# A change to a kernel

A Trainium2 kernel in raw Bass. Each change is traced through the code before it is run; then its result is given, and at the end why.

## The inputs

From the reference program:

~~~python
kernel_name = 'mk_prb_d2_jaxref_r8_d1cbe7'
~~~

The reference program's inputs, by name, type and shape:

~~~text
L0_attn_tokens: float32 [8, 512, 128]
L0_attn_wq: float32 [8, 128, 64]
L0_attn_wk: float32 [8, 128, 64]
L0_attn_wv: float32 [8, 128, 64]
L0_attn_wo: float32 [8, 64, 128]
L0_attn_w_lr: float32 [128, 2]
L0_attn_w_target: float32 [128, 128]
L0_attn_w_gates: float32 [128, 8]
L0_attn_rms_w: float32 [128]
L0_ffn_gate_w: float32 [16, 128]
L0_ffn_gate_bias: float32 [16]
L0_ffn_w1: float32 [16, 64, 128]
L0_ffn_w2: float32 [16, 128, 64]
L0_ffn_w3: float32 [16, 64, 128]
L0_ffn_ws1: float32 [64, 128]
L0_ffn_ws2: float32 [128, 64]
L0_ffn_ws3: float32 [64, 128]
L1_attn_Wq: float32 [128, 128]
L1_attn_Wk: float32 [128, 128]
L1_attn_Wv: float32 [128, 128]
L1_attn_Wo: float32 [128, 128]
L1_ffn_Wqkv: float32 [6, 128, 3072]
L1_ffn_q_scale: float32 [6, 64]
L1_ffn_k_scale: float32 [6, 64]
L1_ffn_Wo: float32 [6, 1024, 128]
L1_ffn_ln_g: float32 [6, 128]
L1_ffn_ln_b: float32 [6, 128]
L1_ffn_W1: float32 [6, 128, 682]
L1_ffn_b1: float32 [6, 682]
L1_ffn_W2: float32 [6, 341, 128]
L1_ffn_b2: float32 [6, 128]
~~~

## The kernel

This version passes the check below. Parts that the changes do not touch are left out, as marked.

~~~python
from contextlib import ExitStack
import numpy as np
import concourse.bass as bass
from concourse import mybir
F32 = mybir.dt.float32
BF16 = mybir.dt.bfloat16
ALU = mybir.AluOpType
ACT = mybir.ActivationFunctionType
AX = mybir.AxisListType
P = 128
D = 128
B, N = 8, 512
T = N // P
NEG = -1.0e30
BANKS, BANK = 8, 512
H0, E0 = 8, 64
PAIRS0 = H0 * E0 // P
EXPERTS, INTER, GROUPS, TOPK, TOPG = 16, 64, 4, 4, 2
CH0 = EXPERTS * INTER // P
H1, E1 = 16, 8
HG = 4
DEPTH, HL, EL, WIN = 6, 16, 64, 32
INNER = HL * EL
PAIRSL = INNER // P
DI = int(D * 4 * 2 / 3)
CW = [114, 114, 113]
QK_SCALE = 8.0
LN_EXP = "natural_log_exp_and_others"
TINY = 2.0 ** 24
LN_TINY_HALF = 12.0 * float(np.log(2.0))
class Steps:
    def __init__(self, sem, keys, past=()):
        self.sem, self.keys, self.past = sem, list(keys), set(past)
        self.at = {k: n + 1 for n, k in enumerate(self.keys)}
        self.n = len(self.keys)
        assert len(self.at) == self.n
        self.sent = 0
    def prime(self, eng):
        if self.n:
            eng.sem_inc(self.sem, self.n)
    def value(self, it, key):
        return (it + 1) * self.n + self.at[key]
    def before(self, it, key):
        return it * self.n + self.at[key]
    def wait(self, eng, it, key):
        if key not in self.past:
            eng.wait_ge(self.sem, self.value(it, key))
    def wait_before(self, eng, it, key):
        if key not in self.past:
            eng.wait_ge(self.sem, self.before(it, key))
    def done(self, ins, key):
        assert self.keys[self.sent % self.n] == key, (key, self.keys[self.sent % self.n])
        self.sent += 1
        ins.then_inc(self.sem, 1)
def settle(eng, passed):
    eng.sem_inc(passed, 1)
class Ring:
    def __init__(self, filled, slots, banks=BANKS):
        self.steps = Steps(filled, [key for key, _ in slots])
        self.banks = banks
        self.index = {key: n for n, (key, _) in enumerate(slots)}
        self.readers = [r for _, r in slots]
    def bank(self, key):
        return self.index[key] % self.banks
    def take(self, pe, it, key):
        n = self.index[key]
        if n >= self.banks:
            for steps, k in self.readers[n - self.banks]:
                steps.wait(pe, it, k)
        else:
            last = max(m for m in range(len(self.readers)) if m % self.banks == n % self.banks)
            for steps, k in self.readers[last]:
                steps.wait_before(pe, it, k)
        return self.bank(key)
    def full(self, eng, it, key):
        self.steps.wait(eng, it, key)
        return self.bank(key)
class Chain:
    def __init__(self, eng, sem, n):
        self.eng, self.sem, self.n, self.sent = eng, sem, n, 0
    def link(self, it, ins):
        ins.then_inc(self.sem, 1)
        self.sent += 1
        self.eng.wait_ge(self.sem, it * self.n + self.sent)
    def end(self):
        assert self.sent == self.n, self.sent
        self.sent = 0
def units_of(heads):
    return [(h, i) for h in range(heads) for i in range(T)]
TURN_LAG, PV_LAG = 4, 6
PROBS, PROBTS = 6, 3
SUMS = 8
# ... lines 93 to 101 left out
SCORE_HEADS = [(0, 3), (3, 6), (6, 9), (9, 12), (12, 14), (14, 16)]
def project(t):
    return [("qk", t, j) for j in range(4)] + [("v", t, j) for j in range(2)]
def turn(t):
    return [("t", t, j) for j in range(4)]
def score(t):
    return [("s", t, g) for g in range(len(SCORE_HEADS))]
def turn_probs(t):
    return [("pt", t, k) for k in range(4)] + ([("pp", t)] if t else [])
def output(t):
    return [("o", t, n) for n in range(2)]
def hidden_chunks():
    return [(a, c) for c in range(3) for a in ("gate", "up")]
BODY = (project(0) + turn_probs(3) + project(1) + output(3) + turn(0) + [("y",)] + score(0)
        + project(2) + turn(1) + [("xt",)] + turn_probs(0) + score(1) + output(0)
        + project(3) + turn(2) + [("xn",)] + turn_probs(1) + score(2) + output(1) + hidden_chunks()
        + turn(3) + turn_probs(2) + score(3) + output(2) + [("y2",)])
TAIL = turn_probs(3) + output(3) + [("y",), ("xt",), ("xn",)] + hidden_chunks() + [("y2",)]
TRIPS = DEPTH * B
class Shared:
    def __init__(self, nc, ctx):
        def sb(name, shape, dt=F32):
            return ctx.enter_context(nc.sbuf_tensor(name, shape, dt))
        self.ident = sb("ident", [P, P])
        self.identb = sb("identb", [P, P], BF16)
        self.maskc = sb("maskc", [P, P], BF16)
        self.maskw = sb("maskw", [P, WIN + P], BF16)
        self.eps5 = sb("eps5", [P, 1])
        self.epst = sb("epst", [P, 1])
        self.lnt = sb("lnt", [P, 1])
        self.state = sb("state", [P, B + 1, N + 1])
        self.psum = [ctx.enter_context(nc.psum_tensor(f"psum{b}", [P, BANK], F32)) for b in range(BANKS)]
def pass0(nc, io, sh, ctx):
    ident, identb, maskc, state, psum = sh.ident, sh.identb, sh.maskc, sh.state, sh.psum
    eps5, epst = sh.eps5, sh.epst
    def sb(name, shape, dt=F32):
        return ctx.enter_context(nc.sbuf_tensor(name, shape, dt))
    def sem(name):
        return ctx.enter_context(nc.semaphore(name))
    def steps(name, keys):
        return Steps(sem(name), keys)
    GR = H0 + EXPERTS
# ... lines 144 to 155 left out
    x, xn, tn = (sb(n, [P, T, D]) for n in ("x", "xn", "tn"))
# ... lines 157 to 186 left out
    maxed = steps("maxed", units)
    turned_v = steps("turned_v", [u for u in units if u[1] % 2 == 0])
    inverted = steps("inverted", units)
    moved = steps("moved", ["tT", "sig", "comb", "x1", "sum"])
    gated = steps("gated", range(CH0 + 1))
    rooted = steps("rooted", ["rstd", "rrms", "rstd1"])
# ... lines 193 to 196 left out
    exped = steps("exped", units)
    turned_s = steps("turned_s", [u for u in units if u[1] % 2 == 1])
# ... lines 199 to 220 left out
    ring = Ring(sem("filled"), slots, BANKS - 2)
# ... lines 222 to 224 left out
    def chunk(c):
        return P if c < CH0 else INTER
# ... lines 227 to 229 left out
    ALL_LOADED = 16 * (len(loads) + 7)
    ALL_MADE = 9
    with nc.Block() as block:
        @block.sync
        def _(sp):
            for dst, name in loads:
                sp.dma_start(dst[tuple(slice(None) for _ in dst.shape)], io[name]).then_inc(const_loaded, 16)
            sp.dma_start(wgr[:, 0:H0], io["wgates"]).then_inc(const_loaded, 16)
            sp.dma_start(wgr[:, H0:GR], io["wroute"]).then_inc(const_loaded, 16)
            sp.dma_start(gbias[:, :], io["gbias"].partition_broadcast(P)).then_inc(const_loaded, 16)
            sp.dma_start(tie16[:, :, :], io["tie16"].partition_broadcast(P)).then_inc(const_loaded, 16)
            sp.dma_start(tie4[:, :, :], io["tie4"].partition_broadcast(P)).then_inc(const_loaded, 16)
            sp.dma_start(w2[:, 0:CH0, :], io["w2"]).then_inc(const_loaded, 16)
            sp.dma_start(w2[0:INTER, CH0, :], io["ws2"]).then_inc(const_loaded, 16)
            sp.sem_inc(stored, 16)
            with sp.Fori(0, B) as it:
                moved.wait_before(sp, it, "x1")
                settle(sp, passed)
                sp.dma_start(x[:, :, :], io["x"][bass.ds(it, 1)].rearrange("s (t p) d -> p (s t) d", p=P)
                             ).then_inc(x_loaded, 16)
                moved.wait(sp, it, "sum")
                settle(sp, passed)
                sp.dma_start(io["sums"][bass.ds(it, 1)].rearrange("s (t p) d -> p (s t) d", p=P), sumout[:, :, :]
                             ).then_inc(stored, 16)
            sp.wait_ge(stored, 16 * B + 16)
        @block.gpsimd
        def _(pool):
            for dst, value in ((eps5[:, :], 1e-5), (epst[:, :], float(np.finfo(np.float32).eps)),
                               (sh.lnt[:, :], LN_TINY_HALF), (qz[:, :, :], 0.0),
                               (v1z[:, :, :, :], 0.0), (state[:, :, :], 0.0)):
                nc.gpsimd.memset(dst, value).then_inc(const_made, 1)
            pool.wait_ge(const_loaded, ALL_LOADED)
            nc.gpsimd.tensor_copy(identb[:, :], ident[:, :]).then_inc(const_made, 1)
            nc.gpsimd.tensor_copy(maskc[:, :], maskc_f[:, :]).then_inc(const_made, 1)
            nc.gpsimd.tensor_copy(sh.maskw[:, :], maskw_f[:, :]).then_inc(const_made, 1)
            scaled.prime(pool)
            def causal(it, tag, heads):
                for n, (h, i) in enumerate(units_of(heads)):
                    p = prob[:, n % PROBS, 0:(i + 1) * P]
                    inverted.wait(pool, it, (tag, n))
                    settle(pool, passed)
                    r = rsum[:, n % SUMS:n % SUMS + 1]
                    if tag == "a":
                        ins = nc.gpsimd.tensor_scalar(p, p, r, sig[:, i, h:h + 1], ALU.mult, ALU.mult)
                    else:
                        ins = nc.gpsimd.tensor_scalar(p, p, r, None, ALU.mult)
                    scaled.done(ins, (tag, n))
            with pool.Fori(0, B) as it:
                moved.wait(pool, it, "sig")
                causal(it, "a", H0)
                causal(it, "b", H1)
# ... lines 281 to 286 left out
            def take(it, key):
                return psum[ring.take(pe, it, key)]
            def turn4(it, key, src):
                ps = take(it, key)
                for t in range(T):
                    last = nc.tensor.transpose(ps[:, t * P:(t + 1) * P], src(t), ident[:, :])
                ring.steps.done(last, key)
            def product(it, key, lhsT, rhs, m=P):
                ps = take(it, key)
                ring.steps.done(nc.tensor.matmul(ps[0:m, :], lhsT, rhs, start=True, stop=True), key)
# ... lines 297 to 406 left out
            def full(it, key):
                return psum[ring.full(act, it, key)]
            def rsqrt(it, key, out, tmp, src, scale, eps):
                chain.link(it, nc.scalar.activation(tmp, src, ACT.Ln, bias=eps[:, 0:1], scale=scale))
                rooted.done(nc.scalar.activation(out, tmp, ACT.Exp, scale=-0.5), key)
            def copy(it, key, dst, src=None, scale=1.0):
                ps = full(it, key)
                copied.done(nc.scalar.activation(dst, ps[:, :] if src is None else src(ps), ACT.Copy, scale=scale),
                            key if key not in names else names[key])
            names = {"xt": "xnT", "x1t": "x1T"}
            def spread_head(it, h):
                spread.done(nc.scalar.activation(qz1[:, h % HG, :], qT1[:, :], ACT.Copy, scale=headmask[:, h:h + 1]), h)
# ... lines 419 to 483 left out
        def _(dve):
# ... lines 485 to 489 left out
            V = nc.vector
            def full(it, key):
                return psum[ring.full(dve, it, key)]
# ... lines 493 to 521 left out
            def gates(it):
                copied.wait(dve, it, "gr")
                chain.link(it, V.tensor_scalar(sig[:, :, :], egr[:, :, :], 1.0, None, ALU.add))
                moved.done(V.reciprocal(sig[:, :, :], sig[:, :, :]), "sig")
# ... lines 526 to 601 left out
                moved.done(V.tensor_tensor(sumout[:, :, :], ps[:, :].rearrange("p (t d) -> p t d", t=T), x1[:, :, :],
                                           ALU.add), "sum")
                chain.end()
def pass1(nc, io, sh, ctx):
    buf = Buffers(nc, ctx)
    transformer(nc, io, sh, buf, ctx, BODY)
    transformer(nc, io, sh, buf, ctx, TAIL)
WK = WIN + P
class Buffers:
    def __init__(self, nc, ctx):
        def sb(name, shape, dt=F32):
            return ctx.enter_context(nc.sbuf_tensor(name, shape, dt))
        self.wqkv, self.wol = sb("wqkv", [P, 3 * INNER]), sb("wol", [P, PAIRSL, D])
        self.w1l, self.w2l = sb("w1l", [P, 2 * DI]), sb("w2l", [P, 3, D])
        self.b1l = sb("b1l", [P, 2, 3])
        self.lng, self.lnb, self.b2l = sb("lng", [P, 1]), sb("lnb", [P, 1]), sb("b2l", [P, 1])
        self.qks = sb("qks", [P, 2, EL])
        self.rot = sb("rot", [P, 4, T, EL])
        self.rots = sb("rots", [P, 4, T, EL])
        self.xw = sb("xw", [P, N + 1])
        self.xm = sb("xm", [P, N + 1])
        self.sq = sb("sq", [P, 2, BANK])
        self.ss, self.ssc = sb("ss", [P, 2 * HL]), sb("ssc", [P, 2, 2 * HL])
        self.lns, self.rn = sb("lns", [P, 2 * HL]), sb("rn", [P, 2, 2 * HL])
        self.cosd, self.sind = sb("cosd", [P, 2, 4, BANK]), sb("sind", [P, 2, 4, BANK])
        self.qk = sb("qk", [P, 4, BANK])
        self.qzl = sb("qzl", [P, 2, HL, P])
        self.kTl = sb("kTl", [P, PAIRSL, N])
        self.vl = sb("vl", [P, T, INNER])
        self.negmaxl = sb("negmaxl", [P, 2, HL])
        self.probl = sb("probl", [P, 2, HL, WK])
        self.pT = sb("pT", [P, HL, P])
        self.pP = sb("pP", [P, HL, WIN])
        self.suml, self.rs = sb("suml", [P, 2, HL]), sb("rs", [P, 2, HL])
        self.oTl = sb("oTl", [P, PAIRSL, N])
        self.stats, self.mv = sb("statsl", [P, T, 6]), sb("mvl", [P, T, 2])
        self.lnv, self.rstd = sb("lnvl", [P, T]), sb("rstdl", [P, T])
        self.x2, self.x2T = sb("x2", [P, T, D]), sb("x2T", [P, N])
        self.gel, self.hf = sb("gel", [P, 2, N]), sb("hf", [P, 3, N])
        self.qkv_loaded, self.o_loaded, self.ffn_loaded, self.rot_loaded, self.made = (
            ctx.enter_context(nc.semaphore(n)) for n in ("qkv_loaded", "o_loaded", "ffn_loaded", "rot_loaded", "made"))
def transformer(nc, io, sh, buf, ctx, order):
    last_part = order is TAIL
    ident, identb, maskw, state, psum = sh.ident, sh.identb, sh.maskw, sh.state, sh.psum
    wqkv, wol, w1l, w2l, b1l, lng, lnb, b2l = buf.wqkv, buf.wol, buf.w1l, buf.w2l, buf.b1l, buf.lng, buf.lnb, buf.b2l
    qks, rot, rots, xw, xm, sq, ss, ssc = buf.qks, buf.rot, buf.rots, buf.xw, buf.xm, buf.sq, buf.ss, buf.ssc
    lns, rn, cosd, sind, qk, qzl, kTl, vl = buf.lns, buf.rn, buf.cosd, buf.sind, buf.qk, buf.qzl, buf.kTl, buf.vl
    negmaxl, probl, pT, pP, suml, rs, oTl, stats = buf.negmaxl, buf.probl, buf.pT, buf.pP, buf.suml, buf.rs, buf.oTl, buf.stats
    mv, lnv, rstd, x2, x2T, gel, hf, qkv_loaded = buf.mv, buf.lnv, buf.rstd, buf.x2, buf.x2T, buf.gel, buf.hf, buf.qkv_loaded
    o_loaded, ffn_loaded, rot_loaded, made = buf.o_loaded, buf.ffn_loaded, buf.rot_loaded, buf.made
    def sem(name):
        return ctx.enter_context(nc.semaphore(name + ("_tail" if last_part else "")))
    def steps(name, keys, rest=lambda key: False):
        if not last_part:
            return Steps(sem(name), keys)
        return Steps(sem(name), [k for k in keys if rest(k)], [k for k in keys if not rest(k)])
    every, of_last = (lambda key: True), (lambda key: key[0] == T - 1)
    pieces = [(t, j) for t in range(T) for j in range(4)]
    groups = [(t, g) for t in range(T) for g in range(len(SCORE_HEADS))]
    fetched = steps("fetched", ["xw"])
    scaled = sem("scaled")
    summed_rot = steps("summed_rot", pieces)
    rotated = steps("rotated", pieces)
    weighed = steps("weighed", groups)
    parts = steps("parts", pieces)
    summed = steps("summed", pieces)
    clamped = steps("clamped", range(T))
    maxed = steps("maxedl", groups)
    weigh_order = [T - 1, *range(T - 1)]
    turned_v = steps("turned_vl", [(t, k) for t in weigh_order for k in (0, 2)], of_last)
    inverted = steps("invertedl", groups)
    mid = steps("mid", ["xm"], every)
    ffn = steps("ffn", ["var", "x2", "x2T"], every)
    hidden = steps("hidden", range(3), every)
    left = steps("left", ["state"], every)
    squared = steps("squared", pieces)
    vcopied = steps("vcopied", [(t, j) for t in range(T) for j in range(2)])
    rooted = steps("rootedl", [0, 1, 2, "ffn", 3], lambda key: key == "ffn")
    tcopied = steps("tcopied", pieces)
    exped = steps("expedl", groups)
    turned_s = steps("turned_sl", [(t, k) for t in weigh_order for k in ([1, 3] + (["pp"] if t else []))], of_last)
    ocopied = steps("ocopied", [(t, j) for t in weigh_order for j in range(2)], of_last)
    gelued = steps("gelued", range(3), every)
    link, rlink, passed = sem("linkl"), sem("rlinkl"), sem("passedl")
    def readers(key):
        kind, at = key[0], key[1:]
        if kind == "qk":
            return [(squared, at)]
        if kind == "v":
            return [(vcopied, at)]
        if kind == "t":
            return [(tcopied, at)]
        if kind == "s":
            return [(exped, at)]
        if kind == "pt":
            return [(turned_s if at[1] % 2 else turned_v, at)]
        if kind == "pp":
            return [(turned_s, (at[0], "pp"))]
        if kind == "o":
            return [(ocopied, at)]
        if kind == "y":
            return [(mid, "xm")]
        if kind == "xt":
            return [(ffn, "x2")]
        if kind == "xn":
            return [(ffn, "x2T")]
        if kind == "gate":
            return [(gelued, at[0])]
        if kind == "up":
            return [(hidden, at[0])]
        return [(left, "state")]
    ring = Ring(sem("filledl"), [(key, readers(key)) for key in order])
    def wait_scored(steps, eng, it, t, key):
        if t == T - 1:
            steps.wait_before(eng, it, key)
        else:
            steps.wait(eng, it, key)
    rest_at = lambda l, s: bass.ds((s + B - 1) % B + 1 - (l * B + s + TRIPS - 1) // TRIPS, 1)
    rest_loads = lambda l, s: (l * B + s + B - 1) // B + 1
    def keys0(t):
        return (t * P - WIN, 0) if t else (0, WIN)
    with nc.Block() as block:
        @block.sync
        def _(sp):
            def load_output(layer):
                sp.dma_start(wol[:, :, :], io["wol"][layer].rearrange("l (c p) d -> p (l c) d", p=P)).then_inc(o_loaded, 16)
            def load_ffn(layer):
                sp.dma_start(w1l[:, :], io["w1l"][layer].rearrange("l p n -> p (l n)")).then_inc(ffn_loaded, 16)
                for dst, name in ((lng, "lng"), (lnb, "lnb"), (b2l, "b2l")):
                    sp.dma_start(dst[:, :], io[name][layer].rearrange("l p -> p l")).then_inc(ffn_loaded, 16)
                at = 0
                for c, m in enumerate(CW):
                    sp.dma_start(w2l[0:m, c, :], io["w2l"][layer][:, at:at + m, :].rearrange("l p d -> p (l d)")
                                 ).then_inc(ffn_loaded, 16)
                    for a in range(2):
                        sp.dma_start(b1l[0:m, a, c:c + 1], io["b1l"][layer][:, a * DI + at:a * DI + at + m]
                                     .rearrange("l p -> p l")).then_inc(ffn_loaded, 16)
                    at += m
            if last_part:
                return
            sp.dma_start(rot[:, :, :, :], io["rot"]).then_inc(rot_loaded, 16)
            load_output(slice(0, 1))
            load_ffn(slice(0, 1))
            with sp.Fori(0, DEPTH) as l:
                it = l * B
                one = bass.ds(l, 1)
                ring.steps.wait_before(sp, it, ("v", T - 1, 1))
                settle(sp, passed)
                sp.dma_start(wqkv[:, :], io["wqkv"][one].rearrange("l p n -> p (l n)")).then_inc(qkv_loaded, 16)
                sp.wait_ge(scaled, l * 4 + 4)
                settle(sp, passed)
                sp.dma_start(qks[:, 0, :], io["qs"][one].to_broadcast([P, EL])).then_inc(qkv_loaded, 16)
                sp.dma_start(qks[:, 1, :], io["ks"][one].to_broadcast([P, EL])).then_inc(qkv_loaded, 16)
                ring.steps.wait(sp, it, ("y",))
                settle(sp, passed)
                load_output(one)
                left.wait(sp, it, "state")
                settle(sp, passed)
                load_ffn(one)
        FFN_LOADS = 4 + 3 * 3
        @block.gpsimd
        def _(pool):
            if last_part:
                return
            for s in (summed_rot, rotated, weighed):
                s.prime(pool)
            pool.sem_inc(scaled, 4)
            nc.gpsimd.memset(qzl[:, :, :, :], 0.0).then_inc(made, 1)
            for dst in (xm[:, :], probl[:, 1, :, :], vl[:, T - 2:T, :], oTl[:, :, :]):
                nc.gpsimd.memset(dst, 0.0).then_inc(made, 1)
            nc.gpsimd.tensor_copy(xw[:, :], state[:, 0, :]).then_inc(fetched.sem, 1)
            pool.wait_ge(rot_loaded, 16)
            def work(it, s, key):
                kind, at = key[0], key[1:]
                if kind == "qk":
                    t, j = at
                    parts.wait(pool, it, at)
                    summed_rot.done(nc.gpsimd.tensor_tensor(cosd[:, t % 2, j, :], cosd[:, t % 2, j, :],
                                                            sind[:, t % 2, j, :], ALU.add), at)
                elif kind == "v" and at[1] == 1:
                    t = at[0]
                    rooted.wait(pool, it, t)
                    for j in range(4):
                        if t:
                            ring.steps.wait(pool, it, ("t", t - 1, j))
                        else:
                            ring.steps.wait_before(pool, it, ("t", T - 1, j))
                        summed_rot.wait(pool, it, (t, j))
                        rotated.done(nc.gpsimd.tensor_tensor(
                            qk[:, j, :].rearrange("p (h c) -> p h c", c=EL),
                            cosd[:, t % 2, j, :].rearrange("p (h c) -> p h c", c=EL),
                            rn[:, t % 2, 8 * j:8 * j + 8].unsqueeze(2).to_broadcast([P, 8, EL]), ALU.mult), (t, j))
                    if t == T - 1:
                        left.wait_before(pool, it, "state")
                        ring.steps.wait(pool, it, key)
                        settle(pool, passed)
                        fetched.done(nc.gpsimd.tensor_copy(
                            xw[:, :], state[:, bass.ds((s + 1) % B, 1), :].rearrange("p s n -> p (s n)")), "xw")
                elif kind == "s":
                    t, g = at
                    a, b = SCORE_HEADS[g]
                    _, c0 = keys0(t)
                    inverted.wait(pool, it, at)
                    p = probl[:, t % 2, a:b, c0:WK]
                    weighed.done(nc.gpsimd.tensor_tensor(
                        p, p, rs[:, t % 2, a:b].unsqueeze(2).to_broadcast([P, b - a, WK - c0]), ALU.mult), at)
            with pool.Fori(0, DEPTH) as l:
                pool.wait_ge(qkv_loaded, l * 48 + 48)
                parts.wait_before(pool, l * B, pieces[-1])
                for a in range(2):
                    scale = qks[:, a, :].rearrange("p (two c) -> p two c", two=2)
                    for b, own in ((2 * a, scale), (2 * a + 1, scale[:, ::-1, :])):
                        nc.gpsimd.tensor_tensor(
                            rots[:, b, :, :].rearrange("p t (two c) -> p t two c", two=2),
                            rot[:, b, :, :].rearrange("p t (two c) -> p t two c", two=2),
                            own.unsqueeze(1).to_broadcast([P, T, 2, EL // 2]), ALU.mult).then_inc(scaled, 1)
                with pool.Fori(0, B) as s:
                    it = l * B + s
                    for key in order:
                        work(it, s, key)
        @block.tensor
        def _(pe):
            ring.steps.prime(pe)
            pe.wait_ge(made, 5)
            def fill(it, l, s, key):
                ps = psum[ring.take(pe, it, key)]
                kind, at = key[0], key[1:]
                t = at[0] if at else 0
                if kind in ("qk", "v"):
                    col = (4 if kind == "v" else 0) * BANK + at[1] * BANK
                    last = nc.tensor.matmul(ps[:, :], xw[:, t * P:(t + 1) * P], wqkv[:, col:col + BANK],
                                            start=True, stop=True)
                elif kind == "t":
                    rotated.wait(pe, it, at)
                    for c in range(4):
                        last = nc.tensor.transpose(ps[:, c * P:(c + 1) * P], qk[:, at[1], c * P:(c + 1) * P], ident[:, :])
                elif kind == "s":
                    if at[1] == 0:
                        tcopied.wait(pe, it, (t, 3))
                    heads = range(*SCORE_HEADS[at[1]])
                    k0, c0 = keys0(t)
# ... lines 843 to 845 left out
                                     start=True, stop=False, skip_group_check=True)
                    for n, h in enumerate(heads):
                        last = nc.tensor.matmul(blocks[:, n, c0:WK], qzl[:, t % 2, h, :],
                                                kTl[:, h // 2, k0:(t + 1) * P],
                                                start=False, stop=(n == len(heads) - 1), skip_group_check=True)
                elif kind == "pt":
                    wait_scored(weighed, pe, it, t, (t, next(g for g, (a, b) in enumerate(SCORE_HEADS) if b >= 4 * at[1] + 4)))
                    for c in range(4):
                        last = nc.tensor.transpose(ps[:, c * P:(c + 1) * P], probl[:, t % 2, 4 * at[1] + c, WIN:WK], ident[:, :])
                elif kind == "pp":
                    settle(pe, passed)
                    for h in range(HL):
                        last = nc.tensor.transpose(ps[0:WIN, h * WIN:(h + 1) * WIN], probl[0:WIN, t % 2, h, 0:WIN],
                                                   ident[0:WIN, 0:WIN])
                elif kind == "o":
                    if at[1] == 0:
                        turned_v.wait(pe, it, (t, 2))
                        turned_s.wait(pe, it, (t, "pp" if t else 3))
                        wait_scored(vcopied, pe, it, t, (t, 1))
                    for n, h in enumerate(range(8 * at[1], 8 * at[1] + 8)):
                        half, col = slice(64 * (h % 2), 64 * (h % 2) + 64), n // 2 * P
                        last = nc.tensor.matmul(ps[half, col:col + P], vl[:, t, h * EL:(h + 1) * EL], pT[:, h, :],
                                                start=(n < 2), stop=(t == 0), skip_group_check=True)
                    for n, h in enumerate(range(8 * at[1], 8 * at[1] + 8) if t else ()):
                        half, col = slice(64 * (h % 2), 64 * (h % 2) + 64), n // 2 * P
# ... lines 871 to 873 left out
                elif kind == "y":
                    pe.wait_ge(o_loaded, rest_loads(l, s) * 16)
                    ocopied.wait(pe, it, (T - 1, 1))
                    for c in range(PAIRSL):
                        last = nc.tensor.matmul(ps[:, :], wol[:, c, :], oTl[:, c, :],
                                                start=(c == 0), stop=(c == PAIRSL - 1))
                elif kind == "xt":
                    pe.wait_ge(ffn_loaded, rest_loads(l, s) * (16 * FFN_LOADS))
                    mid.wait(pe, it, "xm")
                    for c in range(T):
                        last = nc.tensor.transpose(ps[:, c * P:(c + 1) * P], xm[:, c * P:(c + 1) * P], ident[:, :])
                elif kind == "xn":
                    ffn.wait(pe, it, "x2")
                    for c in range(T):
                        last = nc.tensor.transpose(ps[:, c * P:(c + 1) * P], x2[:, c, :], ident[:, :])
                elif kind in ("gate", "up"):
                    if key == ("gate", 0):
                        ffn.wait(pe, it, "x2T")
                    col = (DI if kind == "gate" else 0) + sum(CW[:t])
                    last = nc.tensor.matmul(ps[0:CW[t], :], w1l[:, col:col + CW[t]], x2T[:, :], start=True, stop=True)
                else:
                    hidden.wait(pe, it, 2)
                    for c, m in enumerate(CW):
                        last = nc.tensor.matmul(ps[:, :], w2l[0:m, c, :], hf[0:m, c, :], start=(c == 0), stop=(c == 2))
# ... lines 898 to 902 left out
            with pe.Fori(0, DEPTH) as l:
                with pe.Fori(0, B) as s:
                    it = l * B + s
                    pe.wait_ge(qkv_loaded, l * 48 + 48)
                    fetched.wait_before(pe, it, "xw")
                    for key in order:
                        fill(it, l, s, key)
        @block.scalar
        def _(act):
            for s in (squared, vcopied, rooted, tcopied, exped, turned_s, ocopied, gelued):
                s.prime(act)
            act.wait_ge(made, 5)
            chain = Chain(act, rlink, 1 if last_part else T + 1)
            nc.scalar.preload_act_table_set(LN_EXP)
            def read(it, l, s, key):
                kind, at = key[0], key[1:]
                t = at[0] if at else 0
                if kind in ("up", "y2", "y", "xn") or (kind == "pt" and at[1] % 2 == 0):
                    return
                ps = psum[ring.full(act, it, key)]
                if kind == "qk":
                    parts.wait(act, it, at)
                    n = 4 * t + at[1]
                    if n >= 2:
                        summed.wait(act, it, pieces[n - 2])
                    else:
                        summed.wait_before(act, it, pieces[n - 2])
                    squared.done(nc.scalar.activation(sq[:, n % 2, :], ps[:, :], ACT.Square), at)
                elif kind == "v":
                    vcopied.done(nc.scalar.copy(vl[:, t, BANK * at[1]:BANK * (at[1] + 1)], ps[:, :]), at)
                    if at[1] == 1:
                        clamped.wait(act, it, t)
                        chain.link(it, nc.scalar.activation(lns[:, :], ssc[:, t % 2, :], ACT.Ln))
                        rooted.done(nc.scalar.activation(rn[:, t % 2, :], lns[:, :], ACT.Exp, scale=-0.5,
                                                         bias=sh.lnt[:, 0:1]), t)
                elif kind == "t":
                    src = ps[:, :].rearrange("p (c n) -> p c n", n=P)
                    if at[1] < 2:
                        dst = qzl[:, t % 2, 8 * at[1]:8 * at[1] + 8, :].rearrange("p (c two) n -> p c two n", two=2)
                        nc.scalar.copy(dst[0:EL, :, 0, :], src[0:EL, :, :])
                        last = nc.scalar.copy(dst[EL:P, :, 1, :], src[EL:P, :, :])
                    else:
                        last = nc.scalar.copy(kTl[:, 4 * at[1] - 8:4 * at[1] - 4, t * P:(t + 1) * P], src)
                    tcopied.done(last, at)
                elif kind == "s":
                    maxed.wait(act, it, at)
                    _, c0 = keys0(t)
                    for n, h in enumerate(range(*SCORE_HEADS[at[1]])):
                        last = nc.scalar.activation(probl[:, t % 2, h, c0:WK], ps[:, n * WK + c0:(n + 1) * WK], ACT.Exp,
                                                    bias=negmaxl[:, t % 2, h:h + 1], accum_out=suml[:, t % 2, h:h + 1])
                    exped.done(last, at)
                elif kind == "pt":
                    turned_s.done(nc.scalar.copy(pT[:, 4 * at[1]:4 * at[1] + 4, :], ps[:, :].rearrange("p (h n) -> p h n", n=P)), at)
                elif kind == "pp":
                    turned_s.done(nc.scalar.copy(pP[P - WIN:P, :, :], ps[0:WIN, :].rearrange("p (h n) -> p h n", n=WIN)), (t, "pp"))
                elif kind == "o":
                    ocopied.done(nc.scalar.copy(oTl[:, 4 * at[1]:4 * at[1] + 4, t * P:(t + 1) * P],
                                                ps[:, :].rearrange("p (c n) -> p c n", n=P)), at)
                elif kind == "xt":
                    ffn.wait(act, it, "var")
                    chain.link(it, nc.scalar.activation(lnv[:, :], mv[:, :, 1], ACT.Ln, bias=sh.eps5[:, 0:1]))
                    rooted.done(nc.scalar.activation(rstd[:, :], lnv[:, :], ACT.Exp, scale=-0.5), "ffn")
                elif kind == "gate":
                    if t == 0:
                        act.wait_ge(ffn_loaded, rest_loads(l, s) * (16 * FFN_LOADS))
                    if t == 2:
                        hidden.wait(act, it, 0)
                    m = CW[t]
                    gelued.done(nc.scalar.activation(gel[0:m, t % 2, :], ps[0:m, :], ACT.Gelu, bias=b1l[0:m, 1, t:t + 1]), t)
                    if t == 2:
                        nc.scalar.preload_act_table_set(LN_EXP)
# ... lines 974 to 982 left out
                        read(it, l, s, key)
                    chain.end()
        @block.vector
        def _(dve):
            for s in (parts, summed, clamped, maxed, turned_v, inverted, mid, ffn, hidden, left):
                s.prime(dve)
            dve.wait_ge(made, 5)
            V = nc.vector
            chain = Chain(dve, link, LINKS1)
            HALF = D // 2
            def unshift(ins_of, it_rows=((0, HALF, 0), (HALF, D, 1))):
                for a, b, d in it_rows:
                    last = ins_of(a, b, d)
                return last
            def sum_squares(it, piece):
                squared.wait(dve, it, piece)
                j = piece[1]
                summed.done(V.tensor_reduce(ss[:, 8 * j:8 * j + 8], sq[:, j % 2, :].rearrange("p (h c) -> p h c", c=EL),
                                            AX.X, ALU.add), piece)
            def invert(it, t, g):
                a, b = SCORE_HEADS[g]
                exped.wait(dve, it, (t, g))
                inverted.done(V.reciprocal(rs[:, t % 2, a:b], suml[:, t % 2, a:b]), (t, g))
            def read(it, l, s, key):
                kind, at = key[0], key[1:]
                t = at[0] if at else 0
                if kind == "v" and at[1] == 0:
                    sum_squares(it, (t, 3))
                    summed.wait(dve, it, (t, 3))
                    clamped.done(V.tensor_scalar(ssc[:, t % 2, :], ss[:, :], 1e-24, TINY, ALU.max, ALU.mult), t)
                if kind in ("v", "t", "pp", "o", "gate") or (kind == "pt" and at[1] % 2):
                    return
                ps = psum[ring.full(dve, it, key)]
                if kind == "qk":
                    j = at[1]
                    if t >= 2:
                        rotated.wait(dve, it, (t - 2, j))
                    else:
                        rotated.wait_before(dve, it, (t + 2, j))
                    table = 2 * (j // 2)
                    heads = ps[:, :].rearrange("p (h two c) -> p h two c", two=2, c=EL // 2)
# ... lines 1024 to 1033 left out
                    a, b = SCORE_HEADS[at[1]]
                    nh = b - a
                    blocks = ps[:, 0:nh * WK].rearrange("p (h k) -> p h k", k=WK)
                    maxed.done(V.tensor_reduce(negmaxl[:, t % 2, a:b], blocks[:, :, c0:WK], AX.X, ALU.max, negate=True), at)
                    if at[1]:
                        invert(it, t, at[1] - 1)
                elif kind == "pt":
                    turned_v.done(V.tensor_copy(pT[:, 4 * at[1]:4 * at[1] + 4, :], ps[:, :].rearrange("p (h n) -> p h n", n=P)), at)
                elif kind == "y":
                    mid.done(unshift(lambda a, b, d: V.tensor_tensor(
                        xm[a:b, d:N + d], ps[a:b, :], state[a:b, rest_at(l, s), d:N + d].rearrange("p s n -> p (s n)"),
                        ALU.add)), "xm")
                elif kind == "xt":
# ... lines 1047 to 1052 left out
                    ffn.done(last, "var")
                    ffn.wait(dve, it, "var")
                    rooted.wait(dve, it, "ffn")
                    for c in range(T):
                        last = V.tensor_scalar(x2[:, c, :], ps[:, c * P:(c + 1) * P], mv[:, c, 0:1], rstd[:, c:c + 1],
# ... lines 1058 to 1061 left out
                    ffn.done(V.tensor_scalar(x2T[:, :], ps[:, :], lng[:, 0:1], lnb[:, 0:1], ALU.mult, ALU.add), "x2T")
                elif kind == "up":
                    m = CW[t]
                    gelued.wait(dve, it, t)
                    hidden.done(V.scalar_tensor_tensor(out=hf[0:m, t, :], in0=ps[0:m, :], scalar=b1l[0:m, 0, t:t + 1],
                                                       in1=gel[0:m, t % 2, :], op0=ALU.add, op1=ALU.mult), t)
# ... lines 1068 to 1077 left out
            with dve.Fori(0, DEPTH) as l:
                with dve.Fori(0, B) as s:
                    it = l * B + s
                    dve.wait_ge(scaled, l * 4 + 8)
                    for key in order:
                        read(it, l, s, key)
                        if key[0] == "s" and key[2] == len(SCORE_HEADS) - 1:
                            invert(it, *key[1:])
                    chain.end()
def pass2(nc, io, sh, ctx):
    ident, state, psum = sh.ident, sh.state, sh.psum
    def sb(name, shape, dt=F32):
        return ctx.enter_context(nc.sbuf_tensor(name, shape, dt))
    def sem(name):
        return ctx.enter_context(nc.semaphore(name))
    xf, sums, out = sb("xf", [P, N]), sb("sums_in", [P, T, D]), sb("outs", [P, T, D])
    straight, turned, added, loaded, stored, passed = (sem(n) for n in ("straight", "turned", "added", "loaded",
                                                                         "stored2", "passed2"))
    tokens = "s (t p) d -> p (s t) d"
    with nc.Block() as block:
        @block.sync
        def _(sp):
            sp.sem_inc(stored, 16)
            with sp.Fori(0, B) as s:
                sp.wait_ge(added, s + 1)
                settle(sp, passed)
                sp.dma_start(sums[:, :, :], io["sums"][bass.ds(s, 1)].rearrange(tokens, p=P)).then_inc(loaded, 16)
                sp.wait_ge(added, s + 2)
                settle(sp, passed)
                sp.dma_start(io["out"][bass.ds(s, 1)].rearrange(tokens, p=P), out[:, :, :]).then_inc(stored, 16)
            sp.wait_ge(stored, 16 * B + 16)
        @block.scalar
        def _(act):
            with act.Fori(0, B) as s:
                act.wait_ge(turned, s + 1)
                one = bass.ds(s, 1)
                nc.scalar.copy(xf[0:D // 2, :], state[0:D // 2, one, 0:N].rearrange("p s n -> p (s n)"))
                nc.scalar.copy(xf[D // 2:D, :], state[D // 2:D, one, 1:N + 1].rearrange("p s n -> p (s n)")
                               ).then_inc(straight, 1)
        @block.tensor
        def _(pe):
            pe.sem_inc(turned, 1)
            with pe.Fori(0, B) as s:
                pe.wait_ge(straight, s + 1)
                pe.wait_ge(added, s + 1)
                for t in range(T):
                    last = nc.tensor.transpose(psum[0][:, t * P:(t + 1) * P], xf[:, t * P:(t + 1) * P], ident[:, :])
                last.then_inc(turned, 1)
        @block.vector
        def _(dve):
            dve.sem_inc(added, 1)
            with dve.Fori(0, B) as s:
                dve.wait_ge(turned, s + 2)
                dve.wait_ge(loaded, s * 16 + 16)
                dve.wait_ge(stored, s * 16 + 16)
                nc.vector.tensor_tensor(out[:, :, :], psum[0][:, :].rearrange("p (t d) -> p t d", t=T), sums[:, :, :],
                                        ALU.add).then_inc(added, 1)
# ... lines 1135 to 1138 left out
        sh = Shared(nc, ctx)
# ... lines 1140 to 1160 left out
def masks():
    q, k = np.arange(P)[:, None], np.arange(P)[None, :]
    causal = np.where(k <= q, 0.0, NEG)
    r = np.arange(WIN + P)[None, :] - WIN
    window = np.where((r <= q) & (q <= r + WIN), 0.0, NEG)
    return causal.astype(np.float32), window.astype(np.float32)
def kernel(**inputs):
# ... lines 1168 to 1177 left out
    up = lambda w, shared: np.concatenate([w.reshape(EXPERTS * INTER, D), shared], 0).T
# ... lines 1179 to 1196 left out
    io = {k[3:]: nc.dram_tensor(k, v.shape, mybir.dt.from_np(v.dtype), kind="ExternalInput").ap()
          for k, v in arrays.items()}
    io["out"] = nc.dram_tensor("out", (B, N, D), F32, kind="ExternalOutput").ap()
    io["sums"] = nc.dram_tensor("sums", (B, N, D), F32, kind="Internal").ap()
# ... lines 1201 to 1204 left out
~~~

## The check

Each version is built for the chip and then run in the instruction-level simulator with its race detector on. The run must end, and the outputs must be finite and agree with the reference within bounds. A version can fail by a data race, a semaphore race, a deadlock, NaN or inf, wrong values, a read of memory that it has not written, or a refusal by the build. The simulator fills memory that was never written with NaN and refuses most reads of bytes that still belong to an earlier tile.

## Change 1, to the kernel above

~~~diff
--- before.py
+++ after.py
@@ -112,11 +112,15 @@
     return [("o", t, n) for n in range(2)]
 def hidden_chunks():
     return [(a, c) for c in range(3) for a in ("gate", "up")]
-BODY = (project(0) + turn_probs(3) + project(1) + output(3) + turn(0) + [("y",)] + score(0)
-        + project(2) + turn(1) + [("xt",)] + turn_probs(0) + score(1) + output(0)
-        + project(3) + turn(2) + [("xn",)] + turn_probs(1) + score(2) + output(1) + hidden_chunks()
-        + turn(3) + turn_probs(2) + score(3) + output(2) + [("y2",)])
-TAIL = turn_probs(3) + output(3) + [("y",), ("xt",), ("xn",)] + hidden_chunks() + [("y2",)]
+def mix(a, b):
+    at = [((n + 0.5) / len(x), key) for x in (a, b) for n, key in enumerate(x)]
+    return [key for _, key in sorted(at, key=lambda p: p[0])]
+BODY = (turn(3) + mix(project(0), turn_probs(2)) + mix(score(3), output(2))
+        + turn(0) + mix(project(1), turn_probs(3)) + mix(score(0), output(3)) + [("y",)]
+        + turn(1) + mix(project(2), [("xt",)] + turn_probs(0)) + mix(score(1), output(0) + [("xn",)])
+        + turn(2) + mix(project(3), turn_probs(1)) + mix(score(2), output(1) + hidden_chunks()) + [("y2",)])
+OF_LAST = (turn(3) + turn_probs(2) + score(3) + output(2) + turn_probs(3) + output(3)
+           + [("y",), ("xt",), ("xn",)] + hidden_chunks() + [("y2",)])
 TRIPS = DEPTH * B
 class Shared:
     def __init__(self, nc, ctx):
@@ -605,7 +609,7 @@
 def pass1(nc, io, sh, ctx):
     buf = Buffers(nc, ctx)
     transformer(nc, io, sh, buf, ctx, BODY)
-    transformer(nc, io, sh, buf, ctx, TAIL)
+    transformer(nc, io, sh, buf, ctx, OF_LAST)
 WK = WIN + P
 class Buffers:
     def __init__(self, nc, ctx):
@@ -641,7 +645,7 @@
         self.qkv_loaded, self.o_loaded, self.ffn_loaded, self.rot_loaded, self.made = (
             ctx.enter_context(nc.semaphore(n)) for n in ("qkv_loaded", "o_loaded", "ffn_loaded", "rot_loaded", "made"))
 def transformer(nc, io, sh, buf, ctx, order):
-    last_part = order is TAIL
+    last_part = order is OF_LAST
     ident, identb, maskw, state, psum = sh.ident, sh.identb, sh.maskw, sh.state, sh.psum
     wqkv, wol, w1l, w2l, b1l, lng, lnb, b2l = buf.wqkv, buf.wol, buf.w1l, buf.w2l, buf.b1l, buf.lng, buf.lnb, buf.b2l
     qks, rot, rots, xw, xm, sq, ss, ssc = buf.qks, buf.rot, buf.rots, buf.xw, buf.xm, buf.sq, buf.ss, buf.ssc
@@ -651,37 +655,39 @@
     o_loaded, ffn_loaded, rot_loaded, made = buf.o_loaded, buf.ffn_loaded, buf.rot_loaded, buf.made
     def sem(name):
         return ctx.enter_context(nc.semaphore(name + ("_tail" if last_part else "")))
-    def steps(name, keys, rest=lambda key: False):
-        if not last_part:
-            return Steps(sem(name), keys)
-        return Steps(sem(name), [k for k in keys if rest(k)], [k for k in keys if not rest(k)])
-    every, of_last = (lambda key: True), (lambda key: key[0] == T - 1)
+    def steps(name, step_of):
+        found = lambda keys: [x for x in map(step_of, keys) if x is not None]
+        keys = found(order)
+        return Steps(sem(name), keys, set(found(BODY)) - set(keys))
+    def place(*kinds, only=lambda where: True):
+        return lambda key: key[1:] if key[0] in kinds and only(key[1:]) else None
+    def last_of(kind, step):
+        return lambda key: step if key[0] == kind else None
     pieces = [(t, j) for t in range(T) for j in range(4)]
-    groups = [(t, g) for t in range(T) for g in range(len(SCORE_HEADS))]
-    fetched = steps("fetched", ["xw"])
+    fetched = steps("fetched", lambda key: "xw" if key == ("v", T - 1, 1) else None)
     scaled = sem("scaled")
-    summed_rot = steps("summed_rot", pieces)
-    rotated = steps("rotated", pieces)
-    weighed = steps("weighed", groups)
-    parts = steps("parts", pieces)
-    summed = steps("summed", pieces)
-    clamped = steps("clamped", range(T))
-    maxed = steps("maxedl", groups)
-    weigh_order = [T - 1, *range(T - 1)]
-    turned_v = steps("turned_vl", [(t, k) for t in weigh_order for k in (0, 2)], of_last)
-    inverted = steps("invertedl", groups)
-    mid = steps("mid", ["xm"], every)
-    ffn = steps("ffn", ["var", "x2", "x2T"], every)
-    hidden = steps("hidden", range(3), every)
-    left = steps("left", ["state"], every)
-    squared = steps("squared", pieces)
-    vcopied = steps("vcopied", [(t, j) for t in range(T) for j in range(2)])
-    rooted = steps("rootedl", [0, 1, 2, "ffn", 3], lambda key: key == "ffn")
-    tcopied = steps("tcopied", pieces)
-    exped = steps("expedl", groups)
-    turned_s = steps("turned_sl", [(t, k) for t in weigh_order for k in ([1, 3] + (["pp"] if t else []))], of_last)
-    ocopied = steps("ocopied", [(t, j) for t in weigh_order for j in range(2)], of_last)
-    gelued = steps("gelued", range(3), every)
+    summed_rot = steps("summed_rot", place("qk"))
+    rotated = Steps(sem("rotated"), [] if last_part else pieces, pieces if last_part else ())
+    weighed = steps("weighed", place("s"))
+    parts = steps("parts", place("qk"))
+    summed = steps("summed", place("qk"))
+    clamped = steps("clamped", lambda key: key[1] if key[0] == "v" and key[2] == 0 else None)
+    maxed = steps("maxedl", place("s"))
+    turned_v = steps("turned_vl", place("pt", only=lambda where: where[1] % 2 == 0))
+    inverted = steps("invertedl", place("s"))
+    mid = steps("mid", last_of("y", "xm"))
+    ffn = Steps(sem("ffn"), ["var", "x2", "x2T"])
+    hidden = steps("hidden", lambda key: key[1] if key[0] == "up" else None)
+    left = steps("left", last_of("y2", "state"))
+    squared = steps("squared", place("qk"))
+    vcopied = steps("vcopied", place("v"))
+    rooted = steps("rootedl", lambda key: "ffn" if key[0] == "xt" else key[1] if key[0] == "v" and key[2] == 1 else None)
+    tcopied = steps("tcopied", place("t"))
+    exped = steps("expedl", place("s"))
+    turned_s = steps("turned_sl", lambda key: (key[1], "pp") if key[0] == "pp" else
+                     key[1:] if key[0] == "pt" and key[2] % 2 else None)
+    ocopied = steps("ocopied", place("o"))
+    gelued = steps("gelued", lambda key: key[1] if key[0] == "gate" else None)
     link, rlink, passed = sem("linkl"), sem("rlinkl"), sem("passedl")
     def readers(key):
         kind, at = key[0], key[1:]
@@ -711,11 +717,8 @@
             return [(hidden, at[0])]
         return [(left, "state")]
     ring = Ring(sem("filledl"), [(key, readers(key)) for key in order])
-    def wait_scored(steps, eng, it, t, key):
-        if t == T - 1:
-            steps.wait_before(eng, it, key)
-        else:
-            steps.wait(eng, it, key)
+    def wait_made(steps, eng, it, key, before):
+        (steps.wait_before if before else steps.wait)(eng, it, key)
     rest_at = lambda l, s: bass.ds((s + B - 1) % B + 1 - (l * B + s + TRIPS - 1) // TRIPS, 1)
     rest_loads = lambda l, s: (l * B + s + B - 1) // B + 1
     def keys0(t):
@@ -761,16 +764,9 @@
         FFN_LOADS = 4 + 3 * 3
         @block.gpsimd
         def _(pool):
-            if last_part:
-                return
             for s in (summed_rot, rotated, weighed):
                 s.prime(pool)
             pool.sem_inc(scaled, 4)
-            nc.gpsimd.memset(qzl[:, :, :, :], 0.0).then_inc(made, 1)
-            for dst in (xm[:, :], probl[:, 1, :, :], vl[:, T - 2:T, :], oTl[:, :, :]):
-                nc.gpsimd.memset(dst, 0.0).then_inc(made, 1)
-            nc.gpsimd.tensor_copy(xw[:, :], state[:, 0, :]).then_inc(fetched.sem, 1)
-            pool.wait_ge(rot_loaded, 16)
             def work(it, s, key):
                 kind, at = key[0], key[1:]
                 if kind == "qk":
@@ -782,10 +778,7 @@
                     t = at[0]
                     rooted.wait(pool, it, t)
                     for j in range(4):
-                        if t:
-                            ring.steps.wait(pool, it, ("t", t - 1, j))
-                        else:
-                            ring.steps.wait_before(pool, it, ("t", T - 1, j))
+                        ring.steps.wait(pool, it, ("t", (t - 1) % T, j))
                         summed_rot.wait(pool, it, (t, j))
                         rotated.done(nc.gpsimd.tensor_tensor(
                             qk[:, j, :].rearrange("p (h c) -> p h c", c=EL),
@@ -805,6 +798,14 @@
                     p = probl[:, t % 2, a:b, c0:WK]
                     weighed.done(nc.gpsimd.tensor_tensor(
                         p, p, rs[:, t % 2, a:b].unsqueeze(2).to_broadcast([P, b - a, WK - c0]), ALU.mult), at)
+            if last_part:
+                for key in order:
+                    work(0, 0, key)
+                return
+            for dst in (qzl[:, :, :, :], xm[:, :], qk[:, :, :], kTl[:, :, :], probl[:, :, :, :], vl[:, :, :], oTl[:, :, :]):
+                nc.gpsimd.memset(dst, 0.0).then_inc(made, 1)
+            nc.gpsimd.tensor_copy(xw[:, :], state[:, 0, :]).then_inc(fetched.sem, 1)
+            pool.wait_ge(rot_loaded, 16)
             with pool.Fori(0, DEPTH) as l:
                 pool.wait_ge(qkv_loaded, l * 48 + 48)
                 parts.wait_before(pool, l * B, pieces[-1])
@@ -822,7 +823,7 @@
         @block.tensor
         def _(pe):
             ring.steps.prime(pe)
-            pe.wait_ge(made, 5)
+            pe.wait_ge(made, 7)
             def fill(it, l, s, key):
                 ps = psum[ring.take(pe, it, key)]
                 kind, at = key[0], key[1:]
@@ -832,7 +833,7 @@
                     last = nc.tensor.matmul(ps[:, :], xw[:, t * P:(t + 1) * P], wqkv[:, col:col + BANK],
                                             start=True, stop=True)
                 elif kind == "t":
-                    rotated.wait(pe, it, at)
+                    wait_made(rotated, pe, it, at, t == T - 1)
                     for c in range(4):
                         last = nc.tensor.transpose(ps[:, c * P:(c + 1) * P], qk[:, at[1], c * P:(c + 1) * P], ident[:, :])
                 elif kind == "s":
@@ -849,7 +850,7 @@
                                                 kTl[:, h // 2, k0:(t + 1) * P],
                                                 start=False, stop=(n == len(heads) - 1), skip_group_check=True)
                 elif kind == "pt":
-                    wait_scored(weighed, pe, it, t, (t, next(g for g, (a, b) in enumerate(SCORE_HEADS) if b >= 4 * at[1] + 4)))
+                    wait_made(weighed, pe, it, (t, next(g for g, (a, b) in enumerate(SCORE_HEADS) if b >= 4 * at[1] + 4)), t == 2)
                     for c in range(4):
                         last = nc.tensor.transpose(ps[:, c * P:(c + 1) * P], probl[:, t % 2, 4 * at[1] + c, WIN:WK], ident[:, :])
                 elif kind == "pp":
@@ -861,7 +862,7 @@
                     if at[1] == 0:
                         turned_v.wait(pe, it, (t, 2))
                         turned_s.wait(pe, it, (t, "pp" if t else 3))
-                        wait_scored(vcopied, pe, it, t, (t, 1))
+                        wait_made(vcopied, pe, it, (t, 1), t >= 2)
                     for n, h in enumerate(range(8 * at[1], 8 * at[1] + 8)):
                         half, col = slice(64 * (h % 2), 64 * (h % 2) + 64), n // 2 * P
                         last = nc.tensor.matmul(ps[half, col:col + P], vl[:, t, h * EL:(h + 1) * EL], pT[:, h, :],
@@ -911,7 +912,7 @@
         def _(act):
             for s in (squared, vcopied, rooted, tcopied, exped, turned_s, ocopied, gelued):
                 s.prime(act)
-            act.wait_ge(made, 5)
+            act.wait_ge(made, 7)
             chain = Chain(act, rlink, 1 if last_part else T + 1)
             nc.scalar.preload_act_table_set(LN_EXP)
             def read(it, l, s, key):
@@ -986,7 +987,7 @@
         def _(dve):
             for s in (parts, summed, clamped, maxed, turned_v, inverted, mid, ffn, hidden, left):
                 s.prime(dve)
-            dve.wait_ge(made, 5)
+            dve.wait_ge(made, 7)
             V = nc.vector
             chain = Chain(dve, link, LINKS1)
             HALF = D // 2
@@ -1037,6 +1038,8 @@
                     maxed.done(V.tensor_reduce(negmaxl[:, t % 2, a:b], blocks[:, :, c0:WK], AX.X, ALU.max, negate=True), at)
                     if at[1]:
                         invert(it, t, at[1] - 1)
+                    if at[1] == len(SCORE_HEADS) - 1:
+                        invert(it, t, at[1])
                 elif kind == "pt":
                     turned_v.done(V.tensor_copy(pT[:, 4 * at[1]:4 * at[1] + 4, :], ps[:, :].rearrange("p (h n) -> p h n", n=P)), at)
                 elif kind == "y":
@@ -1081,8 +1084,6 @@
                     dve.wait_ge(scaled, l * 4 + 8)
                     for key in order:
                         read(it, l, s, key)
-                        if key[0] == "s" and key[2] == len(SCORE_HEADS) - 1:
-                            invert(it, *key[1:])
                     chain.end()
 def pass2(nc, io, sh, ctx):
     ident, state, psum = sh.ident, sh.state, sh.psum
~~~

### Trace

1. The diff, in order.
- `mix` is new. `BODY` is rebuilt, and `TAIL` becomes `OF_LAST`, which also holds `turn(3)`, `turn_probs(2)`, `score(3)` and `output(2)`.
- `pass1` and `last_part` use the new name.
- Every `Steps` key list is now derived from `order`. `rotated` and `ffn` are listed by hand.
- `wait_scored` becomes `wait_made` with an explicit `before`.
- Pool: the early return in the tail moves, the tail runs `work`, there are seven memsets instead of five, and the wait on ring key `t` becomes `(t - 1) % T`.
- PE: the waits on `rotated`, `weighed` and `vcopied` change. `made` is awaited at 7 on PE, ACT and DVE.
- DVE: the last `invert` moves into `read`.

2. The merged order. `mix(project(0), turn_probs(2))` has 6 and 5 keys, at .083, .25, … and .1, .3, …: qk0 pt0 qk1 pt1 qk2 pt2 qk3 pt3 v0 pp v1. `mix(score(3), output(2))`: s0 s1 o0 s2 s3 s4 o1 s5 (ties are stable, the score first). For project(2): qk0 xt qk1 pt0 qk2 pt1 qk3 pt2 v0 pt3 v1. For score(1): s0 o0 s1 s2 o1 s3 s4 xn s5. For score(2): o0 s0 o1 s1 gate0 s2 up0 gate1 s3 up1 s4 gate2 s5 up2, then y2. The key counts are 24+19+16+24+8+6+4 = 101, each once, so the assertion on distinct keys holds.

3. Do `done` calls follow the derived keys? `rooted` becomes 0, 1, "ffn", 2, 3, because xt now precedes v(2,1). ACT emits it in that order, and its chain still has five links. `turned_s` starts (2,1),(2,3),(2,pp),(3,1), and `ocopied` is tiles 2, 3, 0, 1, both as ACT walks them. `clamped` and `hidden` can return 0, which `x is not None` keeps. `rotated` by pieces matches Pool at v(0,1) to v(3,1). No assertion fires.

4. Is `qk` safe now that turn(3) runs one trip late? Pool fills (3,j) at v(3,1). Next trip PE does `wait_before(it,(3,j))`, value it*16+12+j+1. At it=0 the prime of 16 meets it and `qk` is the memset zero. At it=1 it needs 29 to 32, that is trip 0's real writes. Pool's t=0 write then waits ring `("t", 3, j)` of the same trip, which PE filled first. Tiles 1 to 3 wait on turns 0 to 2. Both directions are closed.

5. Are `kTl` and `qzl` overwritten early? score(3) reads key columns 352:512. Tile 2's columns are rewritten at turn(2), later in the trip than score(3). Tile 0 is rewritten at turn(0), after the previous trip's score(1). `qzl` slot 1 goes score(1), turn(3), score(3), turn(1); slot 0 goes score(2), turn(0), score(0), turn(2). ACT's copy waits for the turn's fill, which PE issues after the old score matmuls. The Trainium skill's TensorE page says matmuls complete in program order, so the fill count covers those reads. `tcopied.wait(pe, it, (t, 3))` stands before each score group 0. Closed.

6. `vl`. o(2) and o(3) need the previous trip's values: `t >= 2` selects `before`, it*8+6 and it*8+8. o(0) and o(1) use this trip. The window's earlier tile is covered by a smaller count of the same semaphore. Overwrites: v(1) follows o(2), v(2) follows o(3), v(0) follows the previous o(1). Trip 0 reads zeros, since all of `vl` is memset. Closed by PE order and the new memset.

7. `probl`, `rs`, `suml`. Slot 0: score(2), next trip pt(2), score(0), pt(0), score(2). Slot 1: score(3), pt(3), score(1), pt(1), score(3). Only pt(2) reads across a trip, and `t == 2` gives `before`: `weighed` order is 3,0,1,2, so (2,5) is it*24+24. pt k=3 waits for group 5, and pp still follows pt k=3 after mixing, so pp's heads are all weighed. A new `exped` is behind a score fill, behind the pt transposes, behind `weighed` of t-2; that orders `rs` and `negmaxl` reuse too.

8. `pT` and `pP` are single. Each output(t) ends before the next turn_probs: o(2) before pt(3), o(3) before pt(0), o(0) before pt(1), o(1) before the next trip's pt(2). The copies wait on fills issued after those outputs. `oTl`: y waits `ocopied` (3,1), count (it+1)*8+4, including the previous trip's tiles 0 and 1. o(0) is filled after y, so it cannot overwrite early.

9. First reads in trip 0. turn(3) reads `qk`; score(3) reads `kTl` tile 2; pt(2) and pp(2) read `probl` slot 0; y reads `oTl` tiles 0 and 1. All have memsets. Count: qzl, xm, qk, kTl, probl, vl, oTl = 7, equal to `wait_ge(made, 7)`. Softmax on zero scores plus the mask has a nonzero sum. `fetched` still gets its first increment from the `xw` copy.

10. Bank reuse and deadlock. In one trip t3 is 0–3, qk0 4, pt0 5, qk1 6, pt1 7, qk2 8, pt2 9, qk3 10, pt3 11, v0 12. Slot 8 waits `tcopied` (3,0), slot 12 waits `squared` (0,0). Could ACT at pt1 hold what DVE needs at qk1? No: ACT does qk1 first, after DVE's `parts`. A middle place: ACT at gate2 waits `hidden` 0, and up0 is earlier. ACT at xt waits "var" from DVE at xt, which then waits "ffn"; ACT has already passed qk(2,0). Every printed wait points to an earlier key or an earlier action of the same key. Parts of the DVE `qk` branch and the score mask lines are left out.

11. Rotary buffers: `parts` for t≥2 waits `rotated` of t-2, otherwise the previous trip's t+2; `rn` is ordered through `clamped`. Unaffected by mixing, since v(t,1) still follows all four qk.

12. FFN: `x2T` is ready at xn, gate0 comes later; gel slot reuse by gate2 is closed by `hidden.wait(act, it, 0)`. Gelu now alternates with Exp on ACT. The Trainium skill says a function missing from the active table set gives wrong values without a fault, but that the back end normally places a load before each activation needing one. Gelu carries no preload in its printed line, so correctness leans on that placement; the cost is time. Any preload in the left-out lines is unseen.

13. The tail. `weighed` holds (3,0..5), and Pool now runs `work(0, 0, key)`, acting only on s. pt(2), `rotated` and `vcopied` are in `past`, so those waits vanish; the data come from the finished first block. pt(3) waits 6+at, met by six Pool increments after the prime. `inverted` (3,5) is supplied by the moved line in `read`. `link` counts come from y to y2, still in the order; LINKS1 is left out. `made` remains 7.

14. State hand-over: sample it-1 still ends at y2 of trip it, so `rest_at`, `rest_loads` and `left.wait_before` keep their meaning. Pool reads state s+1 while y2 writes s-1, distinct modulo 8.

15. Weighing: no printed line leaves an access unordered. The riskiest new access is turn(3) reading `qk` across the trip boundary, closed by `wait_made(rotated, pe, it, at, t == T - 1)` with Pool's `(t - 1) % T` wait. The Exp/Gelu alternation and left-out lines remain as small doubt. The forecast is that the version passes.

Verdict before the run: it passes the check (chance of passing: 86 in 100).

### Result

The version passed the check.

## Why change 1 passed

A near version deadlocked:

~~~text
DeadlockException: Deadlock detected!
simulate(): machine quiescent with 24 timeline(s) still parked — deadlock:
  core 0 I-7171: parked on SemWait { wait: SyncWait { sync_type: semaphore, id: 165, ant_name: Some("invertedl_tail"), wait_mode: sem_ge_imm, wait_value: Some(12), wait_reg: None }, receive_overhead_ns: 35 }
  core 0 I-7319: parked on SemWait { wait: SyncWait { sync_type: semaphore, id: 159, ant_name: Some("weighed_tail"), wait_mode: sem_ge_imm, wait_value: Some(12), wait_reg: None }, receive_overhead_ns: 29 }
[cut]
~~~

From that version to this one:

~~~diff
--- before.py
+++ after.py
@@ -1039,4 +1039,6 @@
                     if at[1]:
                         invert(it, t, at[1] - 1)
+                    if at[1] == len(SCORE_HEADS) - 1:
+                        invert(it, t, at[1])
                 elif kind == "pt":
                     turned_v.done(V.tensor_copy(pT[:, 4 * at[1]:4 * at[1] + 4, :], ps[:, :].rearrange("p (h n) -> p h n", n=P)), at)
@@ -1083,6 +1085,4 @@
                     for key in order:
                         read(it, l, s, key)
-                        if key[0] == "s" and key[2] == len(SCORE_HEADS) - 1:
-                            invert(it, *key[1:])
                     chain.end()
 def pass2(nc, io, sh, ctx):
~~~

The new `OF_LAST` tail is easiest to break: its score groups must be complete for Pool without the main loop's helper code. The tail order includes `score(3)`, so `inverted` and `weighed` each get six tail keys. Pool runs `work(0, 0, key)` and at group 5 needs `value` = (0 + 1) * 6 + 6 = 12.

DVE's prime gives 6. `invert(it, t, at[1] - 1)` at groups 1 to 5 gives five more, for groups 0 to 4: 11. The added `if at[1] == len(SCORE_HEADS) - 1: invert(it, t, at[1])` gives 12, inside `read`.

In the near version the last `invert` stood only in the loop under `dve.Fori(0, DEPTH)`. The message shows `invertedl_tail` parked at 12 (likely Pool at group 5) and `weighed_tail` at 12 (likely PE at `("pt", 3, 3)`, whose group is 5). The tail's own DVE loop is left out; the message fits one that calls only `read`.

The old kernel was protected because `TAIL` had no score keys. The deciding rule comes from the code: a wait on one of the tail's own semaphores (named with `_tail`) needs its count from increments that the tail really issues; shared ones such as `made` are filled by the first part.

In the main body, turn(3) reading `qk` across trips is held by `wait_made(rotated, pe, it, at, t == T - 1)` and Pool's wait on `("t", (t - 1) % T, j)`. The chip was not run.

The trace in hindsight. Step 13 decided it: "`inverted` (3,5) is supplied by the moved line in `read`", the lines whose lack deadlocked the near version.

Step 10 is false in "Every printed wait points to an earlier key or an earlier action of the same key". At groups 0 to 4 Pool waits `inverted` for g, which DVE sends only at group g + 1, a later key. That closes no cycle, because DVE reaches the next group without Pool's weighing of g.

Step 10 leaned on left-out lines (`qk` branch, mask), step 13 on the tail's DVE loop and `LINKS1`, step 14 on the `y2` write. The pass settles these doubts for the simulator only; the table alternation on a chip was not run.

To carry over. When a shared order gives a peeled tail new work, count for each of its semaphores the increments that the tail itself issues, and check that none sits only in the main loop's body outside the shared function.
